# A change to a kernel

A Trainium2 kernel in raw Bass. Each change is traced through the code before it is run; then its result is given, and at the end why.

## The inputs

From the reference program:

~~~python
kernel_name = 'mk_seq_preln_d2_jaxref_r8_21b268'
~~~

The reference program's inputs, by name, type and shape:

~~~text
L0_attn_token_embeddings: float32 [8, 512, 128]
L0_attn_splat_positions: float32 [64, 128]
L0_attn_splat_log_scales: float32 [64]
L0_attn_splat_amplitudes: float32 [64]
L0_attn_Wv: float32 [128, 128]
L0_attn_Wo: float32 [128, 128]
L0_ffn_weight: float32 [128, 128]
L0_ffn_ln_gamma: float32 [128]
L0_ffn_ln_beta: float32 [128]
L1_attn_Wqa: float32 [128, 64]
L1_attn_Wqb: float32 [64, 128]
L1_attn_Wkva: float32 [128, 32]
L1_attn_Wkvb: float32 [32, 64]
L1_attn_Wout: float32 [128, 128]
L1_attn_bout: float32 [128]
L1_ffn_w_router: float32 [16, 128]
L1_ffn_gate_up_proj: float32 [16, 128, 512]
L1_ffn_down_proj: float32 [16, 256, 128]
L1_ffn_w_gate: float32 [256, 128]
L1_ffn_w_up: float32 [256, 128]
L1_ffn_w_down: float32 [128, 256]
~~~

## The kernel

This version passes the check below. Parts that the changes do not touch are left out, as marked.

~~~python
from contextlib import ExitStack
import numpy as np
import concourse.bass as bass
from concourse import mybir
F32, BF16 = mybir.dt.float32, mybir.dt.bfloat16
I32, U32 = mybir.dt.int32, mybir.dt.uint32
ALU = mybir.AluOpType
ACT = mybir.ActivationFunctionType
AX = mybir.AxisListType.X
REDUCE_ADD, REDUCE_MAX = bass.bass_isa.ReduceOp.add, bass.bass_isa.ReduceOp.max
P = 128
B, T = 8, 512
TILES = T // P
NSPLAT = 64
H, KVH, HD = 16, 4, 8
GRP = H // KVH
QC, KC = H * HD, KVH * HD
RC = QC + KC
NE, FE = 16, 256
# ... lines 20 to 23 left out
ROW = 2 * P + 1
NOBODY = B * T
SLOTS = B * T // P + NE - 1
OUT_R = 8
FULL = (SLOTS - 2) // OUT_R
LANES, AHEAD, BEHIND = 4, 4, 10
MAX_UNITS, SCORE_UNITS = [], []
for pieces in ([(3, 0, 0, 512)], [(3, 1, 0, 512)], [(0, 0, 0, 128), (2, 0, 128, 384)], [(0, 1, 0, 128), (2, 1, 128, 384)],
               [(1, 0, 0, 256), (1, 1, 256, 256)]):
    MAX_UNITS += [(0, pieces), (1, pieces)]
for pieces in ([(0, 0, 0, 512)], [(0, 1, 0, 512)], [(1, 0, 0, 384), (3, 0, 384, 128)], [(1, 1, 0, 384), (3, 1, 384, 128)],
               [(2, 0, 0, 256), (2, 1, 256, 256)]):
    SCORE_UNITS += [(1, pieces), (0, pieces)]
UNITS = len(SCORE_UNITS)
HALF = P // 2
SHIFT_ROW = 48
SPLITS = ((0, 0), (1, 0), (2, 0), (0, 1), (1, 1), (0, 2))
RUNS = ((0, 3), (3, 2), (5, 1))
AV_ORDER = [0, 1, 3, 2]
AV_NEEDS = {0: 4, 1: 8, 3: 8, 2: 10}
MAX_BANKS, SC_BANKS = 3, 2
W_RING = UNITS
PLAN = {(0, 1): [('SPLITA', 1)],
 (0, 2): [('CT', 0)],
# ... lines 48 to 61 stand in the diff
 (2, 7): [('T2', 2)],
 (2, 9): [('QKV0', 2)],
 (3, 0): [('RANK', -1)],
 (3, 3): [('QKV1', 2)],
 (3, 4): [('DOWN', -1), ('CT', 1)]}
DVE_STEPS = {'AVT': [('AVT', 0)],
 'DOWN': [('DOWN', 3)],
 'GATE0': [('GATE0', 0)],
 'GATE1': [('GATE1', 0)],
 'OUTP': [('OUTP', 0), ('STATS3A', 1), ('STATS3B', 2)],
 'QKV0': [('QKV0C', 0), ('QKV0S', 0)],
 'QKV1': [('QKV1C', 0), ('QKV1S', 0)],
 'RANK': [('RANK0', 0), ('RANK1', 1), ('RANK2', 1), ('RANK3', 4)],
 'ROUTER': [('ROUTER0', 1), ('ROUTER1', 1), ('ROUTER2', 3), ('ROUTER3', 4), ('ROUTER4', 6), ('EXPERT_IN', 7)],
 'UP0': [('UP0', 0)],
 'UP1': [('UP1', 0)],
 'Y': [('Y', 0), ('STATS2A', 0), ('STATS2B', 2)]}
ACT_STEPS = {'CT': [('CT', 0)],
 'GATE0': [('GATE0', 0)],
 'GATE1': [('GATE1', 0)],
 'OT': [('OT', 0)],
 'QKV0': [('HIGH', 3), ('MID', 3)],
 'QKV1': [('HIGH', 1), ('MID', 5)],
 'ROUTER': [('ROUTER', 2)],
# ... lines 86 to 88 left out
 'T3': [('T3', 0)]}
POOL_STEPS = {'OUTP': [('NORM3', 8)],
 'QKV0': [('ADD', 1), ('REST', 3), ('LOW', 4)],
 'QKV1': [('ADD', 0), ('REST', 1), ('LOW', 3)],
 'ROUTER': [('EXPERT_IN', 4)],
# ... lines 94 to 97 left out
PRE_PIECES = ("Y", "T2", "QKV0", "QKV1", "SPLITA", "SPLITB", "CT", "UP0", "UP1")
# ... lines 99 to 101 left out
    for kv in range(KVH):
        for u in range(UNITS):
            for name, off in PLAN.get((kv, u), ()):
                if (off < 0 and not prev) or (off > 0 and not nxt):
                    continue
                bank = "pre" if name in PRE_PIECES else "post"
                out.setdefault((kv, u), []).append((name, off, n[bank]))
                n[bank] += 1
    return out, n
def steps_of(order, steps):
    out = {}
    for (kv, u), pieces in order.items():
        for name, off, n in pieces:
            for step, delay in steps.get(name, ()):
                out.setdefault(divmod(kv * UNITS + u + delay, UNITS), []).append((step, name, off, n))
    return out
PRE_USES, POST_USES = plan(True, True)[1]["pre"], plan(True, True)[1]["post"]
HEAD = [("Y", 0), ("T2", 0), ("QKV0", 0), ("QKV1", 0), ("Y", 1), ("SPLITA", 0), ("SPLITB", 0),
        ("T2", 1), ("QKV0", 1), ("QKV1", 1)]
HEAD_MAX = {("T2", 1): range(0, 4), ("QKV0", 1): range(4, UNITS)}
SELECT_AT = {("SPLITB", 0): 0, ("T2", 1): 1, ("QKV0", 1): 2, ("QKV1", 1): 3}
HEAD_USES = len(HEAD) + 1
# ... lines 124 to 130 stand in the diff
    return b // 2 + b % 2
def rows_copied(item):
    kv, i = divmod(item, 3)
    if kv == 0:
        return (1, None, 2)[i]
    return 4 * kv - 2 + (1, 3, 4)[i]
def pre_use(b, n):
    return HEAD_USES + (n if isinstance(b, int) and b == 0 else FIRST_PRE + PRE_USES * (b - 1) + n)
def post_use(b, n):
    return n if isinstance(b, int) and b == 0 else FIRST_POST + POST_USES * (b - 1) + n
def tail_use(name):
    same = [x for x in TAIL if (x in PRE_PIECES) == (name in PRE_PIECES)]
    first = pre_use(B - 1, plan(True, False)[1]["pre"]) if name in PRE_PIECES else post_use(B, 0) + 1
    return first + same.index(name)
def bank_uses(name, b, kv=None):
    if isinstance(b, int) and (name, b) in HEAD:
        return HEAD.index((name, b)) + 1
    if name == "CT" and kv == 0 and isinstance(b, int) and b == 0:
        return HEAD_USES
    if name in TAIL and isinstance(b, int) and b == B - 1:
        return tail_use(name) + 1
    off = {0: 1, None: None}.get(kv, 0) if name == "CT" else next(o for v in PLAN.values() for p, o in v if p == name)
    body = b - off
    order, _ = plan(not isinstance(body, int) or body > 0, not isinstance(body, int) or body < B - 1)
    n = next(n for (slot, u), v in order.items() for p, o, n in v if p == name and (kv is None or CT_OF[slot] == kv))
    return (pre_use if name in PRE_PIECES else post_use)(body, n) + 1
# ... lines 157 to 184 left out
def build(nc, ins, out):
    ctx = ExitStack()
    with ctx:
# ... lines 188 to 196 left out
        xres = sb("xres", [P, B + 1, TILES, P])
# ... lines 198 to 204 left out
        two = range(2)
# ... lines 206 to 210 left out
        before = sb("before", [P, P], BF16)
# ... lines 212 to 233 left out
        down_t = sb("down_t", [P, 2, P])
# ... lines 235 to 281 left out
        top, pri = sb("top", [P, TILES, NE]), sb("pri", [P, TILES])
        onehot = sb("onehot", [P, TILES + 1, NE], BF16)
        place, place_s = sb("place", [P, TILES, NE]), sb("place_s", [P, TILES])
        place_i = [sb(f"place_i{i}", [P, TILES], U32) for i in two]
        th, sg = sb("th", [P, T]), sb("sg", [P, T])
        hid = sb("hid", [P, 2, T])
        rows = [sb(f"rows{i}", [P, TILES, ROW]) for i in two]
        pad_rows = sb("pad_rows", [P, ROW])
        cnt, cnt_i, ntile_i = sb("cnt", [P, NE]), sb("cnt_i", [P, NE], I32), sb("ntile_i", [P, NE], I32)
        ntile, ends = sb("ntile", [P, NE]), sb("ends", [P, NE])
        slot_no = sb("slot_no", [P, 1])
        ended, s_tmp = sb("ended", [P, NE]), sb("s_tmp", [P, NE])
        s_val = sb("s_val", [P, 6])
        s_tab, s_row = sb("s_tab", [P, 2]), sb("s_row", [2, P], I32)
        base_i = sb("base_i", [1, NE], I32)
        slot = [expert_tile([P, ROW]) for i in range(OUT_R)]
        d_xt = [expert_tile([P, P]) for i in two]
        d_th = [expert_tile([P, FE]) for i in two]
        d_h = [expert_tile([P, FE]) for i in two]
        d_ht = [expert_tile([P, FE]) for i in two]
        d_out = [expert_tile([P, P]) for i in range(OUT_R)]
        last_th, last_sg = w_ring[0:2], w_ring[2:4]
        bank = [ctx.enter_context(nc.psum_tensor(f"bank{i}", [P, T], F32)) for i in range(8)]
        MAXB, SCB, AVB, PREB, POSTB = bank[0:3], bank[3:5], bank[5], bank[6], bank[7]
        SELB = bank[3:6] + bank[7:8]
        XTB, D2B, EGB, OB, ZTB = bank[0:2], bank[2], bank[3], bank[4:6], bank[6:8]
        GT_AT = TILES * NSPLAT
        M_AT = GT_AT + NSPLAT
        names = """w_p w_small w_ffn w_attn w_moe w_rope w_experts
            const_pool const_dve ident_ready s_dve s_act s_pe1 s_copy1 s_pe2 s_copy2 beta_part wq_ready
            x_loaded0 x_loaded1 x_loaded2 x_loaded3
            a_stats a_rstd a_mid a_xn a_xt_ps a_xt a_d2_ps a_d2 a_e_ps a_e a_gt_ps a_gt a_et a_m_ps a_m a_o_ps a_den a_x1
            a_stats2 a_rstd2 a_zn a_zt_ps a_zt a_zmax zlim_part zlim_row zlim_one zlim_all zlim
            pre_full pre_free post_full post_free
            zclip x2 arg2 arg3 a_arg a_arg2 xbias rstd2 centred2 xn2_ready rope_mul v_ready rope_add part_hi rest_lo part_mid part_lo
            sel_zero sel_ready first_ps first_rows first_keys parts_stored0 parts_stored1 parts_loaded0 parts_loaded1
# ... lines 318 to 324 stand in the diff
        block = ctx.enter_context(nc.Block())
        @block.sync
        def _(sp):
            load = lambda dst, src, sm: sp.dma_start(dst, src).then_inc(s[sm], 16)
            for q in lanes:
                load(xres[:, q], x_d[q], f"x_loaded{q}")
            load(w_in["p"][:], ins["p"], "w_p")
            with nc.allow_non_contiguous_dma(reason="columns of one value for each partition"):
                load(logs[:], ins["logs"].rearrange("(p a) -> p a", a=1), "w_small")
                load(amp[:], ins["amp"].rearrange("(p a) -> p a", a=1), "w_small")
                load(gamma_c[:], ins["gamma"].rearrange("(p a) -> p a", a=1), "w_small")
                load(beta_c[:], ins["beta"].rearrange("(p a) -> p a", a=1), "w_small")
            for n in ("wv", "wo"):
                load(w_in[n][:], ins[n], "w_attn")
            load(w_in["wffn"][:], ins["wffn"], "w_ffn")
            for n in ("wqa", "wqb", "wkva", "wkvb"):
                load(w_in[n][:], ins[n], "w_attn")
            load(w_in["bout"][:], ins["bout"].rearrange("(a f) -> a f", a=1), "w_attn")
            load(w_in["router"][:], ins["router"], "w_moe")
            load(w_in["wg"][:], ins["wg"].rearrange("(c p) f -> p c f", p=P), "w_moe")
            load(w_in["wu"][:], ins["wu"].rearrange("(c p) f -> p c f", p=P), "w_moe")
            load(w_in["wd"][:], ins["wd"], "w_moe")
            for q in lanes:
                sp.wait_ge(s[f"x_loaded{q}"], 16)
                load(xres[:, LANES + q], x_d[LANES + q], f"x_loaded{q}")
# ... lines 350 to 357 left out
            sp.wait_ge(s["pad_ready"], 1)
            sp.dma_start(rows_d[NE * CAP:NE * CAP + P, :], pad_rows[:]).then_inc(s["pads_sent"], 16)
            sp.wait_ge(s["const_pool"], 20)
            def parts_to_rows(b, par, past):
                sp.wait_ge(s["pre_free"], bank_uses("SPLITB", b))
# ... lines 363 to 376 left out
            def shift_to_rows(b, par, kv, groups):
                g = kv % 2
                sp.wait_ge(s["pre_free"], bank_uses("CT", b, kv))
# ... lines 380 to 401 left out
            sp.wait_ge(s["table"], 1)
            for e in range(PADS_SP):
                end = sp.value_load(base_i[0:1, e:e + 1], min_val=0, max_val=NE * CAP)
                sp.dma_start(rows_d[bass.ds(end, P), :], pad_rows[:]).then_inc(s["pads_sent"], 16)
            for i in two:
                sp.wait_ge(s[f"rows_sent{i}"], 16 * TILES * B // 2)
            sp.wait_ge(s["pads_sent"], 16 * (NE + 1))
            sp.wait_ge(s["table_ready"], 1)
# ... lines 410 to 424 left out
        def _(pool):
# ... lines 426 to 459 left out
            def centre1(b):
                if b >= 3:
                    pool.wait_ge(s["a_gt_ps"], b - 2)
                g.tensor_tensor(a_xn[b % 3][:], xres[:, b], wide(f_rs[:, b, 2]), ALU.add).then_inc(s["a_mid"], 1)
# ... lines 464 to 478 left out
            def res(b):
                return xres[:, b] if isinstance(b, int) else xres[:, bass.ds(b, 1)].rearrange("p a j f -> p (a j) f")
            def norm2(b):
                pool.wait_ge(s["arg2"], 2 * b + 2)
                root(rs2[:, 1], rs2[:, 0], "rstd2")
                g.tensor_tensor(xn2[:], res(b), wide(rs2[:, 2]), ALU.add).then_inc(s["centred2"], 1)
# ... lines 485 to 487 left out
            def norm3(b):
# ... lines 489 to 492 left out
                g.tensor_tensor(xn3[:], res(b), wide(rs3[:, 2]), ALU.add).then_inc(s["centred3"], 1)
# ... lines 494 to 496 left out
            def expert_in(b, par, past):
# ... lines 498 to 500 left out
                g.tensor_tensor(rows[par][:, :, 0:P], xn3[:], wide(score[:, 1]), ALU.mult).then_inc(s["expert_in"], 1)
            def values(b, par, n):
                pool.wait_ge(s["pre_free"], n)
                if not isinstance(b, int) or b >= 2:
                    pool.wait_ge(s["av_ps"], 4 * KVH * (b - 1))
                for e in two:
                    dst = vv[par][:].rearrange("p j (a e) c -> p (j a) e c", e=2)[:, :, e, 16 * e:16 * e + HD]
                    g.tensor_copy(dst, v_next[:].rearrange("p j (a e d) -> p (j a) e d", e=2, d=HD)[:, :, e]).then_inc(s["v_ready"], 1)
            def xbias(b):
                pool.wait_ge(s["centred2"], b + 1)
                xb = res(b)
                g.tensor_tensor(xb, xb, bout_rows[:].unsqueeze(1).to_broadcast([P, TILES, P]), ALU.add)\
                 .then_inc(s["xbias"], 1)
            def add(b, hf):
                if not isinstance(b, int) or 2 * b + hf:
                    pool.wait_ge(s["rest_lo"], 2 * b + hf)
                pool.wait_ge(s["rope_mul"], 6 * b + 3 * hf + 3)
                g.tensor_tensor(rot[:], rot_c[:], rot_s[:], ALU.add).then_inc(s["rope_add"], 1)
            def part_rest(b, hf):
                if not isinstance(b, int) or 2 * b + hf:
                    pool.wait_ge(s["part_lo"], 2 * b + hf)
                pool.wait_ge(s["part_hi"], 2 * b + hf + 1)
                g.tensor_tensor(rest[:], rot[:], parts[:, 2 * hf:2 * hf + 2, :, 0], ALU.subtract).then_inc(s["rest_lo"], 1)
            def part_low(b, hf):
                pool.wait_ge(s["part_mid"], 2 * b + hf + 1)
# ... lines 526 to 533 stand in the diff
                    g.tensor_tensor(idle_pool[:, 0:1], idle_pool[:, 1:2], idle_pool[:, 1:2], ALU.add)
                g.indirect_dma_start(rows_d, bass.IndirectOffsetOnAxis(place_i[par][:, j:j + 1], 0), rows[par][:, j, :],
                                     None, bounds_check=NE * CAP - 1, oob_is_err=False)\
                 .then_inc(s[f"rows_sent{par}"], 16)
            for b in two:
                norm2(b)
                xbias(b)
                for hf in two:
                    add(b, hf)
                    part_rest(b, hf)
                    part_low(b, hf)
                if b == 0:
                    values(0, 0, HEAD.index(("QKV1", 0)) + 1)
            def body(b, par, past, prev=True, nxt=True):
                steps = steps_of(plan(prev, nxt)[0], POOL_STEPS)
                before_prev = past + par - 1 if not isinstance(past, int) or prev else 0
                for kv in range(KVH):
                    for u in range(UNITS):
                        if (kv, u) in SCATTER_AT and b >= 2:
                            down_scatter(b - 2, par, SCATTER_AT[kv, u])
                        if (kv, u) == VALUES_AT and nxt:
                            values(b + 1, 1 - par, bank_uses("QKV1", b + 1))
                        for step, name, off, _ in steps.get((kv, u), ()):
# ... lines 557 to 564 left out
                            else:
                                {"ADD": add, "REST": part_rest, "LOW": part_low}[step](b + 2, int(name[3]))
# ... lines 567 to 588 left out
        def _(act):
# ... lines 590 to 605 left out
            for dst, src in ((wvt[:], bank[0][:, 0:128]), (splat_t[:], bank[0][:, 128:192]),
                             (wqat[:], bank[0][0:64, 192:320]), (wkvat[:], bank[0][0:32, 320:448]),
                             (router_t[:], bank[0][:, 448:464]), (gate_t[:], bank[1][:, 0:256]),
                             (up_t[:], bank[1][:, 256:512]), (down_t[:], bank[2][:, 0:256].rearrange("p (c f) -> p c f", c=2))):
# ... lines 610 to 633 left out
            def centre_z(b):
# ... lines 635 to 637 left out
                for j in range(TILES):
                    a.activation(a_zn[b % 2][:, j], xres[:, b, j], ACT.Identity, bias=a_rs[:, b, 3, j:j + 1], scale=a_rs[:, b, 1, j:j + 1])\
# ... lines 640 to 647 left out
            def t2(b, n):
                act.wait_ge(s["pre_full"], n + 1)
                a.copy(xt2[:], PREB[:]).then_inc(s["pre_free"], 1)
            def high(b, hf):
                act.wait_ge(s["rope_add"], 2 * b + hf + 1)
                if hf == 0 and (not isinstance(b, int) or b > 0):
                    act.wait_ge(s["pre_full"], bank_uses("SPLITB", b - 1))
# ... lines 655 to 658 left out
            def split_a(b, n, par, past):
# ... lines 660 to 662 left out
                a.copy(qt[:, 0:2], PREB[:].bitcast(BF16).rearrange("p (c t) -> p c t", c=2)).then_inc(s["pre_free"], 1)
            def split_b(b, n):
                act.wait_ge(s["pre_full"], n + 1)
                both = PREB[:].bitcast(BF16)
                a.copy(qt[:, 2], both[:, 0:T])
                a.copy(kt[:], both[0:3 * KC, T:2 * T]).then_inc(s["pre_free"], 1)
            def ct(gb, kv, n, groups):
                act.wait_ge(s["pre_full"], n + 1)
                act.wait_ge(s[f"shift_loaded{kv % 2}"], 32 * groups)
                a.copy(shift_t[kv % 2][:], PREB[:].bitcast(BF16)[0:2 * GRP * TILES, 0:P]).then_inc(s["pre_free"], 1)
            def ot(b, n):
                act.wait_ge(s["post_full"], n + 1)
                a.copy(o_t[:], POSTB[:]).then_inc(s["post_free"], 1)
            def t3(b, n):
                act.wait_ge(s["post_full"], n + 1)
                a.copy(xt3[:], POSTB[:]).then_inc(s["post_free"], 1)
# ... lines 679 to 681 left out
            def gate(b, n, hf):
                act.wait_ge(s["post_full"], n + 1)
                a.activation(th[:], POSTB[:], ACT.Tanh, scale=0.5).then_inc(s["tanh_g"], 1)
            def av_copy(b, pair):
                act.wait_ge(s["av_ps"], 4 * (KVH * b + 2 * pair + 2))
                a.copy(av_sb[pair][:], AVB[:]).then_inc(s["av_copied"], 1)
# ... lines 688 to 720 left out
            def body(b, par, past, prev=True, nxt=True):
                steps = steps_of(plan(prev, nxt)[0], ACT_STEPS)
                for kv in range(KVH):
                    for u in range(UNITS):
                        for step, name, off, n in steps.get((kv, u), ()):
# ... lines 726 to 736 left out
                            elif step == "CT":
# ... lines 738 to 741 left out
                            elif step == "T3":
                                t3(b - 1, post)
                            elif step == "ROUTER":
                                router(b - 1)
                            elif step in ("GATE0", "GATE1"):
# ... lines 747 to 758 left out
            for name in TAIL:
                n = tail_use(name)
                if name == "OT":
                    ot(B - 1, n)
                elif name == "T3":
                    t3(B - 1, n)
                elif name == "ROUTER":
                    router(B - 1)
            for hf in two:
                act.wait_ge(s["last_inner"], 2 * hf + 1)
                a.activation(last_th[hf][:], bank[2 * hf][:], ACT.Tanh, scale=0.5).then_inc(s["tanh_g"], 1)
            act.wait_ge(s["table"], 1)
            for e in range(PADS_SP, NE):
                end = act.value_load(base_i[0:1, e:e + 1], min_val=0, max_val=NE * CAP)
                a.dma_start(rows_d[bass.ds(end, P), :], pad_rows[:]).then_inc(s["pads_sent"], 16)
# ... lines 774 to 800 left out
        def _(dve):
# ... lines 802 to 821 left out
            v.tensor_reduce(small_s(3), squares[:], AX, ALU.add).then_inc(s["s_dve"], 1)
# ... lines 823 to 827 left out
            v.tensor_reduce(small[:, 8:9], w_in["wffn"][:], AX, ALU.add, apply_absolute_value=True).then_inc(s["beta_part"], 1)
# ... lines 829 to 834 left out
            def res(b):
                if isinstance(b, int):
                    return lambda j: xres[:, b, j]
                return lambda j: xres[:, bass.ds(b, 1), j].rearrange("p a f -> p (a f)")
            def front(b):
# ... lines 840 to 842 left out
                v.tensor_scalar(f_rs[:, b, 0], f_mv[:, b, :, 1], LN_EPS, None, ALU.add).then_inc(s["a_arg"], 1)
                v.tensor_scalar(f_rs[:, b, 2], f_mv[:, b, :, 0], -1.0, None, ALU.mult).then_inc(s["a_arg"], 1)
            def tables():
                dve.wait_ge(s["s_copy2"], 5)
                v.tensor_scalar(small[:, 10:11], small[:, 9:10], 1.0 / (P * P), EPS_BETA, ALU.mult, ALU.add).then_inc(s["wq_ready"], 1)
# ... lines 848 to 859 left out
                v.memset(xres[:, B], 1.0).then_inc(s["const_dve"], 1)
# ... lines 861 to 866 left out
                v.tensor_copy(pad_rows[:, 2 * P:ROW].bitcast(I32), s_val[:, 1:2].bitcast(I32)).then_inc(s["pad_ready"], 1)
                dve.wait_ge(s["s_dve"], 10)
                v.tensor_copy(e_base[:], e_start[:]).then_inc(s["s_dve"], 1)
            def distance(b):
                dve.wait_ge(s["a_d2_ps"], b + 1)
                v.tensor_scalar(a_et[b % 3], D2B[0:NSPLAT, :], small_s(2), 0.0, ALU.add, ALU.min).then_inc(s["a_d2"], 1)
# ... lines 873 to 877 left out
            def attended(b, h):
# ... lines 879 to 881 left out
                v.tensor_scalar(den[:, 0, 2 * h:2 * h + 2], o[:, :, P], EPS_SPLAT, None, ALU.add).then_inc(s["a_den"], 1)
# ... lines 883 to 885 left out
                for j in two:
                    xb = res(b)(2 * h + j)
                    v.scalar_tensor_tensor(xb, o[:, j, 0:P], den[:, 1, 2 * h + j:2 * h + j + 1], xb, ALU.mult, ALU.add)\
                     .then_inc(s["a_x1"], 1)
            def stats_z(b):
# ... lines 891 to 893 left out
                v.tensor_scalar(a_rs[:, b, 0], a_mv[:, b, :, 1], 1.0 + FFN_LN_EPS, LN_EPS * FFN_LN_EPS, ALU.mult, ALU.add)\
# ... lines 895 to 930 left out
            def y(b, n):
                dve.wait_ge(s["pre_full"], n + 1)
                xb = xres[:, b] if isinstance(b, int) else xres[:, bass.ds(b, 1)].rearrange("p a j f -> p (a j) f")
                v.scalar_tensor_tensor(xb, PREB[:].rearrange("p (j f) -> p j f", j=TILES), small[:, 5:6], xb, ALU.mult, ALU.add)\
                 .then_inc(s["pre_free"], 1)
            def stats2(b, half):
                if half == 0:
                    dve.wait_ge(s["pre_free"], bank_uses("Y", b))
# ... lines 939 to 942 left out
                v.tensor_scalar(rs2[:, 0], mv2[:, :, 1], LN_EPS, None, ALU.add).then_inc(s["arg2"], 1)
                v.tensor_scalar(rs2[:, 2], mv2[:, :, 0], -1.0, None, ALU.mult).then_inc(s["arg2"], 1)
            def qkv(b, n, hf, part):
# ... lines 946 to 948 left out
                o = PREB[:, 0:2 * (RC + KC)].rearrange("p (j f) -> p j f", j=2)
# ... lines 950 to 985 left out
            def avt(b, par, pair, n):
                dve.wait_ge(s["post_full"], n + 1)
                o = POSTB[:].rearrange("p (j h c) -> p j h c", j=TILES, h=2 * GRP)
                v.reciprocal(rden[:], o[:, :, :, HD]).then_inc(s["o_rden"], 1)
                dve.wait_ge(s["o_rden"], 2 * b + pair + 1)
                v.tensor_tensor(o_tok[par][:, :, HALF * pair:HALF * (pair + 1)].rearrange("p j (h d) -> p j h d", h=2 * GRP),
                                o[:, :, :, 0:HD], rden[:].unsqueeze(3).to_broadcast([P, TILES, 2 * GRP, HD]), ALU.mult)\
                 .then_inc(s["post_free"], 1)
            def outp(b, n):
                dve.wait_ge(s["post_full"], n + 1)
                dve.wait_ge(s["xbias"], b + 1)
                xb = xres[:, b] if isinstance(b, int) else xres[:, bass.ds(b, 1)].rearrange("p a j f -> p (a j) f")
                v.tensor_tensor(xb, POSTB[:].rearrange("p (j f) -> p j f", j=TILES), xb, ALU.add).then_inc(s["post_free"], 1)
            def stats3(b, half):
                if half == 0:
                    dve.wait_ge(s["post_free"], bank_uses("OUTP", b))
# ... lines 1002 to 1005 left out
                v.tensor_scalar(rs3[:, 0], mv3[:, :, 1], LN_EPS, None, ALU.add).then_inc(s["arg3"], 1)
                v.tensor_scalar(rs3[:, 2], mv3[:, :, 0], -1.0, None, ALU.mult).then_inc(s["arg3"], 1)
            def router(b, n, part):
                lg = POSTB[:, 0:TILES * NE].rearrange("p (j e) -> p j e", j=TILES)
# ... lines 1010 to 1013 left out
                elif part == 1:
                    dve.wait_ge(s["route"], 5 * b + 1)
                    v.tensor_tensor(top[:], lg, wide(lmax[:]), ALU.is_ge).then_inc(s["post_free"], 1)
                elif part == 2:
                    dve.wait_ge(s["post_free"], n + 1)
# ... lines 1019 to 1026 left out
            def expert_in(b, par, past):
                dve.wait_ge(s["score_tanh"], b + 1)
                v.tensor_scalar(score[:, 1], score[:, 0], 0.5, 0.5, ALU.mult, ALU.add).then_inc(s["route"], 1)
                dve.wait_ge(s[f"rows_sent{par}"], 16 * TILES * past)
                num = token_no[:, b] if isinstance(b, int) else token_no[:, bass.ds(b, 1)].rearrange("p a j -> p (a j)")
                v.tensor_copy(rows[par][:, :, 2 * P].bitcast(I32), num).then_inc(s["numbered"], 1)
            def gate(b, n, hf):
                if hf:
                    dve.wait_ge(s["pre_free"], bank_uses("UP0", b))
                dve.wait_ge(s["tanh_g"], 2 * b + hf + 1)
                v.scalar_tensor_tensor(sg[:], th[:], 1.0, POSTB[:], ALU.add, ALU.mult).then_inc(s["post_free"], 1)
            def up(b, n, hf):
                dve.wait_ge(s["post_free"], bank_uses(f"GATE{hf}", b))
                dve.wait_ge(s["pre_full"], n + 1)
                v.tensor_tensor(hid[:, hf], sg[:], PREB[:], ALU.mult).then_inc(s["pre_free"], 1)
            def rank(b, par, n, part):
                if part == 0:
                    dve.wait_ge(s["post_full"], n + 1)
                    r = POSTB[:, 0:TILES * NE].rearrange("p (j e) -> p j e", j=TILES)
                    v.tensor_tensor(place[:], r, e_base[:].unsqueeze(1).to_broadcast([P, TILES, NE]), ALU.add)\
                     .then_inc(s["place_ready"], 1)
                elif part == 1:
                    dve.wait_ge(s["place_ready"], 4 * b + 1)
                    v.tensor_tensor(e_base[:], POSTB[:, TILES * NE:(TILES + 1) * NE], e_base[:], ALU.add)\
                     .then_inc(s["post_free"], 1)
                    v.tensor_tensor(place[:], place[:], onehot[:, 0:TILES], ALU.mult).then_inc(s["place_ready"], 1)
                elif part == 2:
                    dve.wait_ge(s["place_ready"], 4 * b + 2)
                    v.tensor_reduce(place_s[:], place[:], AX, ALU.add).then_inc(s["place_ready"], 1)
# ... lines 1056 to 1058 left out
            def carry(b, par, n):
                dve.wait_ge(s["post_full"], n + 1)
                xb = xres[:, b] if isinstance(b, int) else xres[:, bass.ds(b, 1)].rearrange("p a j f -> p (a j) f")
                v.scalar_tensor_tensor(rows[par][:, :, P:2 * P], POSTB[:].rearrange("p (j f) -> p j f", j=TILES), 0.5, xb,
                                       ALU.mult, ALU.add).then_inc(s["post_free"], 1)
# ... lines 1064 to 1083 left out
            def body(b, par, past, prev=True, nxt=True):
                steps = steps_of(plan(prev, nxt)[0], DVE_STEPS)
                before_prev = past + par - 1 if not isinstance(past, int) or prev else 0
                for kv in range(KVH):
                    for u in range(UNITS):
# ... lines 1089 to 1093 left out
                        for name, _, off, n in steps.get((kv, u), ()):
# ... lines 1095 to 1101 left out
                            elif name == "OUTP":
# ... lines 1103 to 1107 left out
                            elif name.startswith("ROUTER"):
# ... lines 1109 to 1111 left out
                            elif name in ("GATE0", "GATE1"):
                                gate(b - 1, post, int(name[4]))
                            elif name in ("UP0", "UP1"):
# ... lines 1115 to 1117 left out
                            elif name == "DOWN":
                                carry(b - 1, 1 - par, post)
# ... lines 1120 to 1127 left out
            for name in TAIL:
                n = tail_use(name)
                if name == "OUTP":
# ... lines 1131 to 1136 left out
                    for j in range(TILES):
                        last = v.tensor_scalar(xn3[:, j], xres[:, B - 1, j], rs3[:, 2, j:j + 1], rs3[:, 1, j:j + 1], ALU.add, ALU.mult)
                    last.then_inc(s["xn3_ready"], 1)
                elif name == "ROUTER":
                    for part in range(5):
                        router(B - 1, n, part)
                    expert_in(B - 1, 1, B // 2 - 1)
                elif name == "RANK":
                    rank(B - 1, 1, n, 0)
                    rank(B - 1, 1, n, 1)
                    dve.wait_ge(s["post_free"], n + 1)
                    v.tensor_copy(base_i[:], e_base[0:1, :]).then_inc(s["table"], 1)
                    rank(B - 1, 1, n, 2)
                    rank(B - 1, 1, n, 3)
            for hf in two:
                dve.wait_ge(s["tanh_g"], 2 * B - 1 + hf)
                v.scalar_tensor_tensor(last_sg[hf][:], last_th[hf][:], 1.0, bank[2 * hf][:], ALU.add, ALU.mult).then_inc(s["last_sg"], 1)
                dve.wait_ge(s["last_sg"], hf + 1)
                dve.wait_ge(s["last_inner"], 2 * hf + 2)
                v.tensor_tensor(hid[:, hf], last_sg[hf][:], bank[2 * hf + 1][:], ALU.mult).then_inc(s["last_hid"], 1)
            v.tensor_tensor(cnt[:], e_base[:], e_start[:], ALU.subtract).then_inc(s["table"], 1)
            dve.wait_ge(s["table"], 2)
            v.tensor_scalar(cnt_i[:], cnt[:], float(P - 1), None, ALU.add).then_inc(s["table"], 1)
            dve.wait_ge(s["table"], 3)
            v.tensor_scalar(ntile_i[:], cnt_i[:], P.bit_length() - 1, None, ALU.logical_shift_right).then_inc(s["table"], 1)
            dve.wait_ge(s["table"], 4)
# ... lines 1163 to 1180 stand in the diff
            dve.wait_ge(s["table"], 14)
            v.tensor_scalar(s_tab[:, 0:1], s_val[:, 4:5], float(NE * CAP), None, ALU.min).then_inc(s["table"], 1)
            dve.wait_ge(s["table_ps"], 1)
            v.tensor_copy(s_row[:], bank[4][0:2, 0:P]).then_inc(s["table_ready"], 1)
            def d_step(n, r):
                p = r % 2
                dve.wait_ge(s["d_tanh"], n + 1)
                v.scalar_tensor_tensor(d_th[p][:], d_th[p][:], 1.0, bank[2 + p][:, 0:FE], ALU.add, ALU.mult)\
                 .then_inc(s["d_sg"], 1)
                dve.wait_ge(s["d_sg"], n + 1)
                if not isinstance(n, int) or n >= 2:
                    dve.wait_ge(s["d_ht_ps"], n - 1)
                v.tensor_tensor(d_h[p][:], d_th[p][:], bank[2 + p][:, FE:2 * FE], ALU.mult).then_inc(s["d_hid"], 1)
            def d_output(n, r, past):
                dve.wait_ge(s["d_dn_ps"], n + 1)
                dve.wait_ge(s[f"out_sent{r}"], 16 * past)
                dve.wait_ge(s[f"slot_in{r}"], 16 * past + 16)
                v.scalar_tensor_tensor(d_out[r][:], bank[6 + r % 2][:, 0:P], 0.5, slot[r][:, P:2 * P], ALU.mult, ALU.add)\
                 .then_inc(s["d_out_ready"], 1)
            def d_slot(n, r, past):
                if not isinstance(n, int) or n + 1 < SLOTS:
                    d_step(n + 1, r + 1)
# ... lines 1203 to 1215 left out
        def _(pe):
            t = nc.tensor
            mm = lambda o, l, r, start=True, stop=True: t.matmul(o, l, r, start=start, stop=stop)
# ... lines 1219 to 1235 left out
            mm(bank[3][:, 0:128], wvt[:], w_in["wo"][:]).then_inc(s["s_pe2"], 1)
            mm(bank[3][:, 128:256], wqat[:], w_in["wqb"][:]).then_inc(s["s_pe2"], 1)
            mm(bank[3][:, 256:288], wkvat[:], kv_cols[:, :, 0]).then_inc(s["s_pe2"], 1)
            mm(bank[3][:, 288:320], wkvat[:], kv_cols[:, :, 1]).then_inc(s["s_pe2"], 1)
            mm(bank[3][:, 320:384], ones[0:NSPLAT, :], diag_a[:]).then_inc(s["s_pe2"], 1)
            mm(bank[3][:, 384:512], ones[0:1, :], w_in["bout"][:]).then_inc(s["s_pe2"], 1)
            pe.wait_ge(s["beta_part"], 1)
            mm(bank[2][:, 256:257], ones[:], small[:, 8:9]).then_inc(s["s_pe2"], 1)
            pe.wait_ge(s["s_copy2"], 5)
            def keep_warm(n, at=0):
                for _ in range(n):
                    mm(bank[at][:], identb[:], zt[:, B, 0:2 * P].bitcast(BF16))
            def turn_tiles(dst, src, idn=None):
                for j in range(TILES):
                    last = t.transpose(dst[:, P * j:P * j + P], src(j), ident[:])
                return last
# ... lines 1252 to 1254 left out
            def distance(b):
# ... lines 1256 to 1258 left out
                mm(D2B[0:NSPLAT, :], splat_t[:], a_xt[b % 2][:], stop=False)
                pe.wait_ge(s["a_xt"], 2 * b + 2)
                mm(D2B[0:NSPLAT, :], a_rows[:], a_sq[b % 2][:], start=False).then_inc(s["a_d2_ps"], 1)
            def turn_e(b):
# ... lines 1263 to 1265 left out
                mm(EGB[:, 0:NSPLAT], a_et[b % 3][:, 0:P], ident[0:NSPLAT, 0:NSPLAT])
                for j in range(1, TILES):
                    last = t.transpose(EGB[:, NSPLAT * j:NSPLAT * j + NSPLAT], a_et[b % 3][:, P * j:P * j + P], ident[0:NSPLAT, 0:NSPLAT])
                last.then_inc(s["a_e_ps"], 1)
            def gather(b):
                pe.wait_ge(s["a_e"], b + 1)
                for j in range(TILES):
                    last = mm(EGB[:, GT_AT:M_AT], a_xn[b % 3][:, j], a_e[b % 2][:, j], j == 0, j == TILES - 1)
                last.then_inc(s["a_gt_ps"], 1)
            def mix(b):
                pe.wait_ge(s["a_gt"], b + 1)
                mm(EGB[0:NSPLAT, M_AT:M_AT + P], a_gt[b % 2][:], wvo[:]).then_inc(s["a_m_ps"], 1)
            def attend(b, h):
# ... lines 1279 to 1281 left out
                for j in two:
                    tile = 2 * h + j
                    last = mm(OB[h][:, (P + 1) * j:(P + 1) * (j + 1)], a_et[b % 3][:, P * tile:P * tile + P], a_m[b % 2][:])
                last.then_inc(s["a_o_ps"], 1)
# ... lines 1286 to 1312 left out
            mm(EGB[:, 0:1], ones[0:1, :], zlim[0:1, 1:2]).then_inc(s["zlim_all"], 1)
# ... lines 1314 to 1319 left out
            def post_bank(n):
                if not isinstance(n, int) or n > 0:
                    pe.wait_ge(s["post_free"], n)
            def y(b, n):
                pre_bank(n)
                pe.wait_ge(s["zclip"], b + 1)
                for j in range(TILES):
                    last = mm(PREB[:, P * j:P * j + P], zc[:, P * j:P * j + P], wq[:])
                last.then_inc(s["pre_full"], 1)
            def t2(b, n):
                pre_bank(n)
                pe.wait_ge(s["xn2_ready"], b + 1)
                turn_tiles(PREB, lambda j: xn2[:, j]).then_inc(s["pre_full"], 1)
            def qkv(b, n, hf):
                pre_bank(n)
                for j in two:
                    c = P * (2 * hf + j)
                    last = mm(PREB[:, (RC + KC) * j:(RC + KC) * (j + 1)], xt2[:, c:c + P], wqkv[:])
                last.then_inc(s["pre_full"], 1)
            def split_a(b, n):
                pre_bank(n)
                pe.wait_ge(s["part_lo"], 2 * b + 2)
                both = PREB[:].bitcast(BF16)
                for c in two:
                    for j in range(TILES):
                        last = t.transpose(both[:, T * c + P * j:T * c + P * j + P], parts[:, j, 0:QC, c], identb[:])
                last.then_inc(s["pre_full"], 1)
            def split_b(b, n):
                pre_bank(n)
                both = PREB[:].bitcast(BF16)
                for j in range(TILES):
                    t.transpose(both[:, P * j:P * j + P], parts[:, j, 0:QC, 2], identb[:])
                for j in range(TILES):
                    last = t.transpose(both[0:3 * KC, T + P * j:T + P * j + P], parts[:, j, QC:RC].rearrange("p k c -> p (k c)"), identb[:])
                last.then_inc(s["pre_full"], 1)
            def ct(gb, kv, n):
                pre_bank(n)
                pe.wait_ge(s["shift_split"], 2 * (KVH * gb + kv) + 2)
                t.transpose(PREB[:].bitcast(BF16)[0:2 * GRP * TILES, 0:P], shift[kv % 2][:].rearrange("p r c n -> p (r c n)"), identb[:])\
                 .then_inc(s["pre_full"], 1)
            def avt(b, pair, n):
                post_bank(n)
                pe.wait_ge(s["av_copied"], 2 * b + pair + 1)
                turn_tiles(POSTB, lambda j: av_sb[pair][:, P * j:P * j + P]).then_inc(s["post_full"], 1)
            def ot(b, par, n):
                post_bank(n)
                turn_tiles(POSTB, lambda j: o_tok[par][:, j]).then_inc(s["post_full"], 1)
            def outp(b, n):
                post_bank(n)
                for j in range(TILES):
                    last = mm(POSTB[:, P * j:P * j + P], o_t[:, P * j:P * j + P], w_in["wout"][:])
                last.then_inc(s["post_full"], 1)
            def t3(b, n):
                post_bank(n)
                pe.wait_ge(s["xn3_ready"], b + 1)
                turn_tiles(POSTB, lambda j: xn3[:, j]).then_inc(s["post_full"], 1)
            def router(b, n):
                post_bank(n)
                for j in range(TILES):
                    last = mm(POSTB[:, NE * j:NE * j + NE], xt3[:, P * j:P * j + P], router_t[:])
                last.then_inc(s["post_full"], 1)
            def inner(b, n, w, hf, pre=False):
                (pre_bank if pre else post_bank)(n)
                mm((PREB if pre else POSTB)[:], w[:, P * hf:P * hf + P], xt3[:]).then_inc(s["pre_full" if pre else "post_full"], 1)
            def rank(b, n):
# ... lines 1385 to 1387 left out
                mm(POSTB[:, 0:(TILES + 1) * NE], before[:], hot, True, False)
                for k in range(1, TILES + 1):
                    last = mm(POSTB[:, NE * k:(TILES + 1) * NE], onesb[:], hot[:, 0:NE * (TILES + 1 - k)], False, k == TILES)
                last.then_inc(s["post_full"], 1)
            def down_shared(b, n):
                post_bank(n)
                pe.wait_ge(s["pre_free"], bank_uses("UP1", b))
                down_products()
            def down_products():
                for j in range(TILES):
                    for c in two:
                        last = mm(POSTB[:, P * j:P * j + P], hid[:, c, P * j:P * j + P], down_t[:, c], c == 0, c == 1)
                last.then_inc(s["post_full"], 1)
            def last_inner(i, w, hf):
                mm(bank[i][:], w[:, P * hf:P * hf + P], xt3[:]).then_inc(s["last_inner"], 1)
# ... lines 1403 to 1418 left out
            def max_piece(b, par, kv, u, i):
# ... lines 1420 to 1422 left out
                mm(o[:, at:at + n], q8[par][HALF * r:HALF * r + SHIFT_ROW, 2 * kv + j, P * qtile:P * qtile + P],
                   k8[par][HALF * r:HALF * r + SHIFT_ROW, kv, 0:n], i == 0, False)
            def max_mask(b, kv, u, part):
                r, pieces = MAX_UNITS[u]
                half, o = slice(HALF * r, HALF * r + HALF), diagonal(MAXB[max_bank(b, kv, u)], [at + n - P for _, _, at, n in pieces])
                if part == 0:
                    mm(o, (pick if r else identb)[half], over(causal[2 if r else 0][half], pieces), False, False)
                else:
                    mm(o[:, :, HALF:P], (identb if r else pick)[half], over(causal[0 if r else 1][half, HALF:P], pieces), False, True)\
# ... lines 1432 to 1441 left out
            def score_piece(b, par, kv, u, i):
# ... lines 1443 to 1445 left out
                rows = slice(HALF * r, HALF * r + SHIFT_ROW + 2)
                mm(o[:, at:at + n], k8[par][rows, kv, P * ktile:P * ktile + P], q8[par][rows, 2 * kv + j, P * ktile:T], i == 0, False)
            def score_mask(b, kv, u, part):
                r, pieces = SCORE_UNITS[u]
                half, o = slice(HALF * r, HALF * r + HALF), diagonal(bank[score_bank(b, kv, u)], [at for _, _, at, _ in pieces])
                if part == 0:
                    mm(o[:, :, 0:HALF], (pick if r else identb)[half], over(causal_t[2 if r else 0][half, 0:HALF], pieces), False, False)
                else:
                    mm(o, (identb if r else pick)[half], over(causal_t[0 if r else 1][half], pieces), False, True).then_inc(s["score_ps"], 1)
# ... lines 1455 to 1475 left out
            def av(b, par, kv, ktile):
# ... lines 1477 to 1483 left out
                for u, (r, pieces) in enumerate(SCORE_UNITS):
                    for k, j, at, n in pieces:
                        if k == ktile:
                            c = 32 * (2 * j + r)
                            last = t.matmul(AVB[c:c + 32, P * ktile:T], vv[par][:, ktile, kv], w_ring[u][:, at:at + n],
                                            start=kv % 2 == 0 and ktile == AV_ORDER[0], stop=kv % 2 == 1 and ktile == AV_ORDER[-1])
                last.then_inc(s["av_ps"], 1)
            def select(kv):
# ... lines 1492 to 1495 left out
                for i in range(3):
# ... lines 1497 to 1502 left out
                    if i == 1:
                        last = mm(o, sel_k[:, kv], kt[:])
                    else:
                        half = slice(HALF * (j // 4), HALF * (j // 4) + HALF)
                        for c in range(3):
                            last = mm(o, sel_q[half, j % 4, c], qt[half, c], c == 0, c == 2)
                    last.then_inc(s["first_ps"], 1)
# ... lines 1510 to 1519 left out
            def body(b, par, past, prev=True, nxt=True):
                order, _ = plan(prev, nxt)
                for kv in range(KVH):
                    for u in range(UNITS):
                        for name, off, n in order.get((kv, u), ()):
# ... lines 1525 to 1535 left out
                            elif name == "CT":
# ... lines 1537 to 1541 left out
                            elif name == "OUTP":
                                outp(b - 1, post)
                            elif name == "T3":
                                t3(b - 1, post)
                            elif name == "ROUTER":
                                router(b - 1, post)
                            elif name in ("GATE0", "GATE1"):
                                inner(b - 1, post, gate_t, int(name[4]))
                            elif name in ("UP0", "UP1"):
# ... lines 1551 to 1553 left out
                            elif name == "DOWN":
# ... lines 1555 to 1570 left out
            body(B - 1, 1, B // 2 - 1, nxt=False)
            for ktile in AV_ORDER[1:]:
                av(B - 1, 1, KVH - 1, ktile)
            avt(B - 1, 1, post_use(B, 0))
            for name in TAIL:
                n = tail_use(name)
                if name == "OT":
                    ot(B - 1, 1, n)
                elif name == "OUTP":
                    outp(B - 1, n)
                    pe.wait_ge(s["max_done"], KVH * UNITS * B)
                    keep_warm(WARM_NORM)
                elif name == "T3":
                    t3(B - 1, n)
                elif name == "ROUTER":
                    router(B - 1, n)
                    last_inner(0, gate_t, 0)
                    last_inner(1, up_t, 0)
                elif name == "RANK":
                    rank(B - 1, n)
                    last_inner(2, gate_t, 1)
                    last_inner(3, up_t, 1)
# ... lines 1593 to 1604 stand in the diff
                t.transpose(bank[r % 2][:, 0:P], slot[r % OUT_R][:, 0:P], ident[:]).then_inc(s["d_xt_ps"], 1)
            def d_gate_up(n, r, e):
                pe.wait_ge(s["d_xt_ready"], n + 1)
                mm(bank[2 + r % 2][:], d_xt[r % 2][:], gate_up[:, bass.ds(e, 1)].rearrange("p a f -> p (a f)"))\
                  .then_inc(s["d_gu_ps"], 1)
            def d_turn_inner(n, r):
                pe.wait_ge(s["d_hid"], n + 1)
                for c in two:
                    last = t.transpose(bank[4 + r % 2][:, P * c:P * c + P], d_h[r % 2][:, P * c:P * c + P], ident[:])
                last.then_inc(s["d_ht_ps"], 1)
            def d_down(n, r, e):
                pe.wait_ge(s["d_ht_ready"], n + 1)
                if not isinstance(n, int) or n >= 2:
                    pe.wait_ge(s["d_out_ready"], n - 1)
                for c in two:
                    last = mm(bank[6 + r % 2][:, 0:P], d_ht[r % 2][:, P * c:P * c + P],
                              down[:, bass.ds(e, 1), c].rearrange("p a f -> p (a f)"), c == 0, c == 1)
                last.then_inc(s["d_dn_ps"], 1)
            numbers = {}
            def expert(n):
                if n not in numbers:
                    numbers[n] = pe.value_load(s_row[1:2, n:n + 1], min_val=0, max_val=NE - 1)
# ... lines 1627 to 1671 left out
~~~

## The check

Each version is built for the chip and then run in the instruction-level simulator with its race detector on. The run must end, and the outputs must be finite and agree with the reference within bounds. A version can fail by a data race, a semaphore race, a deadlock, NaN or inf, wrong values, a read of memory that it has not written, or a refusal by the build. The simulator fills memory that was never written with NaN and refuses most reads of bytes that still belong to an earlier tile.

## Change 1, to the kernel above

~~~diff
--- before.py
+++ after.py
@@ -48,14 +48,13 @@
  (0, 3): [('SPLITB', 1)],
  (0, 5): [('AVT', -1)],
  (0, 8): [('OT', -1)],
- (0, 9): [('OUTP', -1)],
+ (1, 0): [('OUTP', -1)],
  (1, 3): [('Y', 2)],
  (1, 5): [('CT', 0)],
- (1, 7): [('T3', -1)],
- (1, 8): [('GATE0', -1)],
- (1, 9): [('UP0', -1)],
- (2, 0): [('ROUTER', -1)],
- (2, 1): [('CT', 0)],
+ (1, 8): [('T3', -1)],
+ (1, 9): [('GATE0', -1)],
+ (2, 0): [('UP0', -1)],
+ (2, 1): [('ROUTER', -1), ('CT', 0)],
  (2, 4): [('GATE1', -1)],
  (2, 5): [('UP1', -1)],
  (2, 6): [('AVT', 0)],
@@ -124,7 +123,7 @@
 FIRST_PRE, FIRST_POST = plan(False, True)[1]["pre"], plan(False, True)[1]["post"]
 TAIL = ["OT", "OUTP", "T3", "ROUTER", "RANK", "DOWN"]
 PADS_SP = 9
-WARM_NORM, WARM_SLOT = 16, 24
+WARM_NORM, WARM_SLOT = 16, 28
 WARM_HEAD = {("Y", 0): 3, ("T2", 0): 22, ("QKV0", 0): 2, ("QKV1", 0): 4, ("Y", 1): 6, ("SPLITA", 0): 11, ("SPLITB", 0): 4}
 WARM_SELECT = 4
 def stores(b):
@@ -318,7 +317,7 @@
             max_ps max_done max_joined shift_split shift_loaded0 shift_loaded1
             score_ps exp_done av_ps av_copied o_rden stats3 rstd3 centred3 xn3_ready
             route score_tanh expert_in tanh_g place_ready numbered
-            rows_sent0 rows_sent1 pads_sent pad_ready table table_ps table_ready last_inner last_sg last_hid
+            rows_sent0 rows_sent1 pads_sent pad_ready table table_ps table_ready last_inner last_sg last_hid last_down last_rows
             slot_in0 slot_in1 slot_in2 slot_in3 slot_in4 slot_in5 slot_in6 slot_in7 d_xt_ps d_xt_ready d_gu_ps d_tanh d_sg d_hid d_ht_ps d_ht_ready d_dn_ps
             d_out_ready out_sent0 out_sent1 out_sent2 out_sent3 out_sent4 out_sent5 out_sent6 out_sent7""".split()
         s = {n: sem(n) for n in names}
@@ -526,8 +525,11 @@
                 g.tensor_tensor(parts[:, 2 * hf:2 * hf + 2, :, 2], rest[:], parts[:, 2 * hf:2 * hf + 2, :, 1], ALU.subtract)\
                  .then_inc(s["part_lo"], 1)
             def down_scatter(b, par, j):
+                if b == B - 1:
+                    pool.wait_ge(s["last_rows"], j + 1)
+                elif j == 0:
+                    pool.wait_ge(s["post_free"], bank_uses("DOWN", b))
                 if j == 0:
-                    pool.wait_ge(s["post_free"], bank_uses("DOWN", b))
                     pool.wait_ge(s["expert_in"], b + 1)
                     pool.wait_ge(s["numbered"], b + 1)
                     pool.wait_ge(s["place_ready"], 4 * b + 4)
@@ -1163,18 +1165,25 @@
             v.tensor_copy(ntile[:], ntile_i[:]).then_inc(s["table"], 1)
             dve.wait_ge(s["table"], 5)
             v.tensor_tensor_scan(ends[:], ones[:, 0:NE], ntile[:], 0.0, ALU.mult, ALU.add).then_inc(s["table"], 1)
-            carry(B - 1, 1, tail_use("DOWN"))
+            def last_carry(j):
+                dve.wait_ge(s["last_down"], j + 1)
+                v.scalar_tensor_tensor(rows[1][:, j, P:2 * P], POSTB[:, P * j:P * j + P], 0.5, xres[:, B - 1, j],
+                                       ALU.mult, ALU.add).then_inc(s["last_rows"], 1)
+            last_carry(0)
             dve.wait_ge(s["table"], 6)
             v.tensor_scalar(ended[:], ends[:], slot_no[:, 0:1], None, ALU.is_le).then_inc(s["table"], 1)
+            last_carry(1)
             dve.wait_ge(s["table"], 7)
             v.tensor_reduce(s_val[:, 0:1], ended[:], AX, ALU.add).then_inc(s["table"], 1)
             v.tensor_tensor(s_tmp[:], ended[:], ntile[:], ALU.mult).then_inc(s["table"], 1)
+            last_carry(2)
             dve.wait_ge(s["table"], 9)
             v.tensor_reduce(s_val[:, 1:2], s_tmp[:], AX, ALU.add).then_inc(s["table"], 1)
             v.tensor_scalar(s_tab[:, 1:2], s_val[:, 0:1], float(NE - 1), None, ALU.min).then_inc(s["table"], 1)
             dve.wait_ge(s["table"], 11)
             v.tensor_tensor(s_val[:, 2:3], slot_no[:], s_val[:, 1:2], ALU.subtract).then_inc(s["table"], 1)
             v.tensor_scalar(s_val[:, 3:4], s_val[:, 0:1], float(CAP), None, ALU.mult).then_inc(s["table"], 1)
+            last_carry(3)
             dve.wait_ge(s["table"], 13)
             v.scalar_tensor_tensor(s_val[:, 4:5], s_val[:, 2:3], float(P), s_val[:, 3:4], ALU.mult, ALU.add)\
              .then_inc(s["table"], 1)
@@ -1593,12 +1602,15 @@
                 elif name == "DOWN":
                     post_bank(n)
                     pe.wait_ge(s["last_hid"], 2)
-                    down_products()
+                    for j in range(TILES):
+                        for c in two:
+                            last = mm(POSTB[:, P * j:P * j + P], hid[:, c, P * j:P * j + P], down_t[:, c], c == 0, c == 1)
+                        last.then_inc(s["last_down"], 1)
             pe.wait_ge(s["table"], 15)
             t.transpose(bank[4][0:2, 0:P], s_tab[:], ident[:]).then_inc(s["table_ps"], 1)
             pe.wait_ge(s["table_ready"], 1)
             keep_warm(WARM_SLOT)
-            pe.wait_ge(s["post_free"], tail_use("DOWN") + 1)
+            pe.wait_ge(s["last_rows"], TILES)
             pe.wait_ge(s["w_experts"], 32)
             def d_turn(n, r, past):
                 pe.wait_ge(s[f"slot_in{r % OUT_R}"], 16 * (past + r // OUT_R) + 16)
~~~

### Trace

1. The diff, in order.
   - PLAN: OUTP moves (0,9)→(1,0), T3 (1,7)→(1,8), GATE0 (1,8)→(1,9), UP0 (1,9)→(2,0), ROUTER (2,0)→(2,1), where it is listed before CT. This touches PREB, POSTB, `pre_*`, `post_*`.
   - WARM_SLOT 24→28: more `keep_warm` matmuls into bank[0].
   - Two new semaphores, `last_down` and `last_rows`.
   - `down_scatter`: for b = B-1 a wait on `last_rows` for each j replaces the `post_free` wait.
   - DVE tail: `carry(B - 1, ...)` becomes four `last_carry(j)` on POSTB[:, 128j:128j+128] and rows[1][:, j, P:2P].
   - PE tail: DOWN increments `last_down` for each j; the later wait becomes `last_rows` ≥ 4.

2. Use numbers. The counter n follows the slot order of each bank. Post order before: AVT, OT, OUTP, T3, GATE0, ROUTER, GATE1, AVT, RANK, DOWN. After: AVT(0,5), OT(0,8), OUTP(1,0), T3(1,8), GATE0(1,9), ROUTER(2,1), GATE1(2,4), and so on, the same order. Pre: Y(1,3), CT(1,5), UP0(2,0), CT(2,1), also unchanged. Each slot keeps its kv row for CT, so `CT_OF[slot]` sees the same CT slots. The values of `bank_uses` are unchanged, except that no last DOWN increment of `post_free` comes at the end.

3. Delays. OUTP at (1,0) gives STATS3A (1,1), STATS3B (1,2), NORM3 (1,8); T3 is at (1,8), the same distance as before. ROUTER at (2,1) gives ROUTER0/1 (2,2), ACT ROUTER (2,3), ROUTER2 (2,4), ROUTER3 (2,5), ROUTER4 (2,7), DVE EXPERT_IN (2,8), Pool EXPERT_IN (2,5).

4. Does ROUTER against GATE1 make a cycle? ROUTER3 used to stand at (2,4) before GATE1; now GATE1 (2,4) precedes it on DVE. GATE1 waits for `tanh_g`, which ACT gives at (2,4) after its ROUTER step at (2,3). A cycle needs ACT's router to wait for ROUTER3. Its body is left out. The printed use is `score[:, 1] = 0.5 * score[:, 0] + 0.5` after `score_tanh`, which suits a tanh of the row maximum `lmax`; that is ready by `wait_ge(s["route"], 5 * b + 1)`, after ROUTER0 at (2,2). Nothing printed ties ACT to ROUTER3.

5. PE at (2,1): ROUTER waits for GATE0's `post_free` (DVE (1,9)), CT for UP0's `pre_free` (DVE (2,0)). DVE's UP0 waits for GATE0 and for `pre_full` from PE (2,0). All precede; no loop. `th` for GATE1 is rewritten only after POSTB passed through ROUTER, hence after GATE0's read. Pool's EXPERT_IN and DVE's EXPERT_IN shift together.

6. Added warm matmuls: bank[0] was last read by DVE's `last_sg` op for hf = 0, before `last_hid` reaches 2, and PE waited for that. Four more writes on the same queue add no reader.

7. DVE tail, counts. PE: j=0 gives `last_down` 1, ... j=3 gives 4. `last_carry(0)` waits for 1, `last_carry(3)` for 4. PE's DOWN needs `post_bank(n)`, met by RANK part 1, and `last_hid` 2, both earlier on DVE. PE's next wait is `table` 15, after issuing all eight products, so DVE is not held by it. `last_carry` does not touch `table`, so its totals 6, 7, 9, 11, 13 stay. No deadlock here.

8. Do the accumulate bits break? Each j opens with start True, which clears the whole bank's bits, but group j-1 has closed and matmuls run in order; bits, not data, are cleared. The values of column block j-1 remain.

9. Is there a bank conflict? DVE reads POSTB[:, 0:128] after `last_down` 1 while PE may write POSTB[:, 128:256]: the bytes differ, but the bank is the same. The Trainium skill's PSUM page says that a TensorE write and a VectorE read of one bank × quadrant at once collide, whatever the columns. No wait stops PE from overlapping. By bytes, every read is ordered after its own products through `last_down`. The setup's six products into bank[3] also increment `s_pe2` one by one, a sign of evacuation while later columns are written, though the waits are left out. This stays the one open danger: a detector working by bank would report it, one working by bytes would not.

10. Pool. For b = 7, scatter j waits for `last_rows` j+1; DVE has then written rows[1][:, j, 128:256]. The first half comes from `expert_in` 8, the number from `numbered`, place from `place_ready` 32; these waits still stand under j == 0. While scatter 0 reads rows[1][:, 0], DVE writes [:, 1]; disjoint. Earlier scatters of rows[1] ended by `rows_sent1` ≥ 16·4·3 in `expert_in(B - 1, 1, 3)`.

11. `if b == B - 1` has no isinstance guard, which many such tests elsewhere have. If the comparison were truthy, loop trips would wait for `last_rows` and hang. The unguarded `b >= 2` runs in the same Pool body. The calls that pass the middle values of b are not printed; an ordinary inequality result sends them to the `elif`, with the old wait at j == 0. The remaining j follow in order behind j = 0.

12. PE's end wait: `last_rows` 4 means that all four DVE reads of bank 7 are done before `d_down` reuses it for r odd. Only DVE increments `last_rows`, in order, so no semaphore race. Shapes are [128,128] throughout, with one PSUM input for DVE, which is legal. No SBUF grows.

13. Weighing: every byte has an ordered producer, the counts close, and the slot shifts keep both bank orders. The riskiest access is `last_carry`'s read of POSTB beside PE's later columns, ordered for its own bytes by `dve.wait_ge(s["last_down"], j + 1)`; the bank overlap is the main doubt, with the unguarded equality second. The forecast is a pass, held moderately.

Verdict before the run: it passes the check (chance of passing: 62 in 100).

### Result

The version failed with a data race.

~~~text
PsumBankConflict: PSUM bank conflict (core 0): DVE READ(bank7) and the earlier PE WRITE(bank7) both use PSUM bank 7, partitions 0-31, and nothing orders them: the earlier instruction is PE instruction #3732 and engine DVE is only synchronized with PE instructions through #3726.
Prior Instruction I-11372 :  PE Matmult out=[dt.float32@bank7_set+384:[[512, 128], [1, 128]]] in=[dt.float32@down_t_set+128:[[256, 128], [1, 128]], dt.float32@hid_set+896:[[1024, 128], [1, 128]]] start_tensor_calc=False stop_tensor_calc=True tile_size=(128, 128) tile_position=(0, 0)  update:S[last_down]++1
Current Instruction I-5959 : DVE TensorScalarPtr wait:S[last_down]>=1 out=[dt.float32@rows1_set+128:[[1028, 128], [1, 128]]] in=[dt.float32@bank7_set:[[512, 128], [1, 128]], 0.5, dt.float32@xres_set+3584:[[4608, 128], [1, 128]]] op0=AluOpType.mult reverse0=False op1=AluOpType.add reverse1=False apply_transpose=False is_tensor_scalar_addr=False is_scalar_tensor_tensor=True is_tensor_tensor_scan=False negate_second_output=False  update:S[last_rows]++1
~~~

## Trying a fix

Step 9 found it: I-5959, `last_carry(0)`, waits only for `last_down` 1 (PE #3726), while I-11372 (#3732), tile 3's second product, writes columns from 384 of bank 7. Each tile needs its own bank; 0 to 3 are free at `last_hid` 2, keeping the staggered overlap.

~~~diff
--- before.py
+++ after.py
@@ -1168,5 +1168,5 @@
             def last_carry(j):
                 dve.wait_ge(s["last_down"], j + 1)
-                v.scalar_tensor_tensor(rows[1][:, j, P:2 * P], POSTB[:, P * j:P * j + P], 0.5, xres[:, B - 1, j],
+                v.scalar_tensor_tensor(rows[1][:, j, P:2 * P], bank[j][:, 0:P], 0.5, xres[:, B - 1, j],
                                        ALU.mult, ALU.add).then_inc(s["last_rows"], 1)
             last_carry(0)
@@ -1605,5 +1605,5 @@
                     for j in range(TILES):
                         for c in two:
-                            last = mm(POSTB[:, P * j:P * j + P], hid[:, c, P * j:P * j + P], down_t[:, c], c == 0, c == 1)
+                            last = mm(bank[j][:, 0:P], hid[:, c, P * j:P * j + P], down_t[:, c], c == 0, c == 1)
                         last.then_inc(s["last_down"], 1)
             pe.wait_ge(s["table"], 15)
~~~

`last_carry(j)` now reads a bank whose last product raised `last_down` to j+1. Before the products, `last_hid` 2 covers the ACT and DVE reads of banks 0 to 3. Afterwards `keep_warm` overwrites bank 0 only past `table` 15 and `table_ready`, both behind `last_carry(3)`; expert turns follow `last_rows` 4. Counts and space are unchanged. A left-out reader of these banks, or a left-out wait for the dropped `post_free` increment, remains the risk, and looks small. Chance of passing: 88 in 100.

The patched version passed the check.

The run confirms that one bank for each column block removes the conflict and shows no second fault; the patched version was not run on a chip. The patch cures the fault: `last_carry(j)` still overlaps the later products, which now go to other banks, so nothing of the change is given up. That banks 0 to 3 have no further reader there rests partly on left-out lines, as the forecast said.

## Why change 1 failed

The rule comes from the check's message and from the Trainium skill's PSUM page alike: two engines on one bank × 32-partition quadrant collide whatever the columns. Before the change, `carry` waited for `post_full`, which `down_products()` raised once, after all eight products.

A chip would be at risk too: that page measures matmul writes beside VectorE reads as raising `PSUM_COLLISION`, with mostly wrong data read. Whether the two meet in a given chip execution was not run.

The trace in hindsight. Step 9 reached the fault, quoted the right rule and wrote "No wait stops PE from overlapping", then left it open by supposing a checker that goes by bytes. Its support was the six products into `bank[3]` that increment `s_pe2` singly; the waits on them are not printed, so they show nothing about overlapping reads. Step 13 then called the read "ordered for its own bytes" and forecast a pass. The check's own text does not say that races are judged by bytes; the result counts this conflict as a data race.

Step 11 leaves open how the comparison evaluates, since the calls that pass the middle values of b are not printed. The patched version leaves that test as it was and passed. Step 4 also infers from the use of `score` what ACT's left-out router waits for.

To carry over. When one completion signal for a PSUM bank is split into one per column block, check whether TensorE still writes other columns of that bank while the reader runs: the bank × quadrant has to be ordered, not only the bytes.
